# A change to a kernel

A Trainium2 kernel in raw Bass. Each change is traced through the code before it is run; then its result is given, and at the end why.

## The inputs

From the reference program:

~~~python
kernel_name = 'mk_seq_preln_d1_jaxref_r4_ec02d0'
~~~

The reference program's inputs, by name, type and shape:

~~~text
L0_attn_x: float32 [8, 1024, 256]
L0_attn_w_qkv: float32 [768, 256]
L0_attn_w_out: float32 [256, 256]
L0_attn_b_out: float32 [256]
L0_ffn_norm1_w: float32 [256]
L0_ffn_norm2_w: float32 [256]
L0_ffn_Wq: float32 [256, 256]
L0_ffn_Wdkv: float32 [128, 256]
L0_ffn_Wuk: float32 [256, 128]
L0_ffn_Wuv: float32 [256, 128]
L0_ffn_Wo: float32 [256, 256]
L0_ffn_ln_g: float32 [128]
L0_ffn_ln_b: float32 [128]
L0_ffn_gate_w: float32 [4, 256]
L0_ffn_gate_b: float32 [4]
L0_ffn_W1: float32 [4, 1024, 256]
L0_ffn_b1: float32 [4, 1024]
L0_ffn_W2: float32 [4, 256, 1024]
L0_ffn_b2: float32 [4, 256]
~~~

## The kernel

This version passes the check below. Parts that the changes do not touch are left out, as marked.

~~~python
from contextlib import ExitStack
import concourse.bass as bass
from concourse import mybir
P = 128
D = 256
HEADS, HD = 16, 16
LAT = 128
EXPERTS, HID = 4, 1024
B, T = 8, 1024
TT = T // P
DC = D // P
HC = HID // P
HALF = 512
GROUP = 4
GROUPS = HEADS // GROUP
VC = P // GROUP
PARTS = 3
TERMS = [(0, 0), (1, 0), (2, 0), (0, 1), (1, 1), (0, 2)]
STACK = len(TERMS) * HD
SCALE = 1.0 / 4.0
MASKED = -1e30
SLOTS = 3
F32 = mybir.dt.float32
BF16 = mybir.dt.bfloat16
ALU = mybir.AluOpType
ACT = mybir.ActivationFunctionType
AX_X = mybir.AxisListType.X
STEPS = []
# ... lines 29 to 32 left out
NSTEP = len(STEPS)
NALL = GROUPS * NSTEP
# ... lines 35 to 41 left out
        half = STEPS[i][0]
# ... lines 43 to 58 left out
def closes(s):
    i = s % NSTEP
    return i == NSTEP - 1 or STEPS[i + 1][0] != STEPS[i][0]
UNITS = [("q", 0), ("k", 0), ("q", 1), ("k", 1)]
NU = len(UNITS)
SCHED = [attention_schedule(0), attention_schedule(1)]
def plan_slots():
    uses = [("xt", 0, c) for c in range(DC)]
    uses += [("proj", 0, 0), ("proj", 0, 1)]
    for u in range(NU):
        uses.append(("swap", 0, u))
        if u + 2 < NU:
            uses.append(("proj", 0, u + 2))
    uses += [("v", 0, h) for h in range(2)]
    uses += [x for x in SCHED[0] if x[0] in ("num", "den")]
    uses += [("yt", 0, c) for c in range(DC)] + [("op", 0, h) for h in range(2)]
    uses += [("xt", 1, c) for c in range(DC)]
    uses += [("lat",), ("proj", 1, 0), ("proj", 1, 2), ("lt",), ("swap", 1, 0), ("swap", 1, 2)]
    uses += [("proj", 1, 1), ("proj", 1, 3), ("swap", 1, 1), ("swap", 1, 3)]
    uses += [("v", 1, h) for h in range(2)]
    uses += [x for x in SCHED[1] if x[0] in ("num", "max")]
    uses += [("yt", 1, c) for c in range(DC)] + [("op", 1, h) for h in range(2)]
    uses += [("xt", 2, c) for c in range(DC)]
    uses += [("gate",), ("oht",)] + [("b2", h) for h in range(2)]
    for e in range(EXPERTS):
        uses += [("h", e, h, n) for h in range(2) for n in range(HC // 2)]
        uses += [("y", e, h) for h in range(2)]
    return {key: n for n, key in enumerate(uses)}
ORDER = [[0, 1, 2, 3], [0, 2, 1, 3]]
SLOT = plan_slots()
BANK = {x: n for n, x in enumerate(x for a in range(2) for x in SCHED[a] if x[0] in ("ot", "mx"))}
HALVES = {x: n for n, x in enumerate(("pv", a, s) for a in range(2) for s in range(NALL) if closes(s))}
def jobs_before(a, n, rotated):
    return 2 * n + rotated if a == 0 else 2 * NU + n
def build(nc, x, wqkv, wout, bout, norms, wq, wdkv, wuk, wuv, wo, lnp, gate, gate_b, w1, b1, w2, b2,
          cos, sin, perm, ident_f, ident_b, mask_b, out):
    scratch = nc.dram_tensor("head_parts", (6, HEADS, PARTS, HD, T), BF16, kind="Internal").ap()
    max_scratch = nc.dram_tensor("max_parts", (2, PARTS, GROUP, T), BF16, kind="Internal").ap()
    with ExitStack() as ctx:
        def sb(name, shape, dt=F32):
            return ctx.enter_context(nc.sbuf_tensor(name, shape, dt))
        def sem(name):
            return ctx.enter_context(nc.semaphore(name))
        slots = [ctx.enter_context(nc.psum_tensor(f"slot{i}", [P, 2 * HALF], F32)) for i in range(SLOTS)]
        o_bank = ctx.enter_context(nc.psum_tensor("o_bank", [P, HALF], F32))
        t_bank = ctx.enter_context(nc.psum_tensor("t_bank", [P, HALF], F32))
# ... lines 105 to 113 left out
        gate_b_sb = sb("gate_b_sb", [P, EXPERTS])
        norms_sb = sb("norms_sb", [P, 2, DC])
        ln_sb = sb("ln_sb", [P, 2])
        b1_sb = sb("b1_sb", [P, EXPERTS, HC])
        b2_sb = sb("b2_sb", [EXPERTS, D])
        cos_sb = sb("cos_sb", [P, 2, T])
        sin_sb = sb("sin_sb", [P, 2, T])
        perm_sb = sb("perm_sb", [P, 2, P])
        idf = sb("idf", [P, P])
        idb = sb("idb", [P, P], BF16)
        mask_sb = sb("mask_sb", [P, 2, P], BF16)
        xs = sb("xs", [P, TT, D])
        xn = sb("xn", [P, TT, D])
        zs = sb("zs", [P, TT, D])
        xt = sb("xt", [P, DC, T])
        tmp = sb("tmp", [P, 4 * T])
# ... lines 130 to 135 left out
        plain = sb("plain", [P, 2, 2, GROUP * T], BF16)
        turned = sb("turned", [P, 2, 2, GROUP * T], BF16)
        prob = sb("prob", [P, 2, GROUP * HALF])
# ... lines 139 to 149 left out
        top = sb("top", [P, TT])
        onehot = sb("onehot", [P, TT, EXPERTS])
        oht = sb("oht", [EXPERTS, T])
        hidden = [prob[:, :, :].rearrange("p a n -> p (a n)"), tmp[:, :]]
        expert = [plain[:, i].rearrange("p a n -> p (a n)").bitcast(F32) for i in range(2)]
        s_const = sem("s_const")
        values_padded = sem("values_padded")
        ones_written = sem("ones_written")
# ... lines 158 to 163 left out
        normed = sem("normed")
# ... lines 165 to 168 left out
        onehot_ready = sem("onehot_ready")
        parts_out = [sem(f"parts_out{i}") for i in range(2)]
        stack_in = [sem(f"stack_in{i}") for i in range(2)]
        pv_done = sem("pv_done")
# ... lines 173 to 177 left out
        max_out = sem("max_out")
        max_in = [sem(f"max_in{i}") for i in range(2)]
        xr_done = sem("xr_done")
        w_landed = [sem(f"w_landed{i}") for i in range(2)]
        out_done = sem("out_done")
        in_loop = ([x_landed, v_step, var_ready, std_ready, normed, bias_added, cos_done,
                    rot_done, split_done, onehot_ready, pv_done, o_filled, o_drained, t_filled, t_drained,
                    max_split, max_out, xr_done, out_done] + slot_filled + slot_drained
                   + parts_out + stack_in + max_in + w_landed)
        def filled(eng, key):
            n = SLOT[key]
            eng.wait_ge(slot_filled[n % SLOTS], n // SLOTS + 1)
            return slots[n % SLOTS]
        def wait_drained(eng, key):
            n = SLOT[key]
            eng.wait_ge(slot_drained[n % SLOTS], n // SLOTS + 1)
        def drained(key):
            return slot_drained[SLOT[key] % SLOTS]
        consts = [(wqkv_sb, wqkv), (wout_sb, wout), (wq_sb, wq), (wdkv_sb, wdkv), (wuk_sb, wuk), (wuv_sb, wuv),
                  (wo_sb, wo), (gate_sb, gate), (bout_sb, bout), (gate_b_sb, gate_b), (norms_sb, norms),
                  (ln_sb, lnp), (b1_sb, b1), (b2_sb, b2), (cos_sb, cos), (sin_sb, sin), (perm_sb, perm),
                  (idf, ident_f), (idb, ident_b), (mask_sb, mask_b)]
        with nc.Block(no_gpsimd_drain=True) as block:
            @block.sync
            def _(sp):
                for dst, src in consts:
                    sp.dma_start(dst[:], src).then_inc(s_const, 16)
                sp.wait_ge(s_const, 16 * len(consts))
            @block.vector
            def _(dve):
                nc.vector.memset(vs[:], 0.0).then_inc(values_padded, 1)
                dve.wait_ge(values_padded, 1)
                nc.vector.memset(vs[:, :, :, HD:HD + 1], 1.0).then_inc(values_padded, 1)
                dve.wait_ge(values_padded, 2)
            @block.gpsimd
            def _(pool):
                for par in range(2):
                    nc.gpsimd.memset(turned[STACK:STACK + PARTS, par, 1, :], 1.0).then_inc(ones_written, 1)
                pool.wait_ge(ones_written, 2)
        with nc.Fori(0, B, 1) as b:
            with nc.Block(no_gpsimd_drain=True) as block:
                x_b = x[bass.ds(b, 1)].rearrange("b (t p) d -> p (b t) d", p=P)
                out_b = out[bass.ds(b, 1)].rearrange("b (t p) d -> p (b t) d", p=P)
                @block.sync
                def _(sp):
                    sp.dma_start(xs[:], x_b).then_inc(x_landed, 16)
                    def store_parts(a, n, rotated):
                        tensor, blk = UNITS[ORDER[a][n]]
                        job = jobs_before(a, n, rotated)
                        row = 4 * a + 2 * rotated * (1 - a) + (tensor == "k")
                        sp.wait_ge(split_done, job + 1)
                        for t in range(PARTS):
                            sp.dma_start(scratch[row, 8 * blk:8 * blk + 8, t],
                                         parts[:, job % 2, t, :]).then_inc(parts_out[job % 2], 16)
                    def load_stack(dst, row, g, side, par):
                        h0 = GROUP * g
                        at = 0
# ... lines 235 to 240 left out
                    def load_group(a, g):
                        par = g % 2
                        if a == 0:
                            if g >= 2:
                                sp.wait_ge(pv_done, NSTEP * (g - 1))
                            for par_out in range(2):
                                sp.wait_ge(parts_out[par_out], 16 * PARTS * (2 if g < 2 else 4))
                            for side in range(2):
                                load_stack(plain[:, par, side], side, g, side, par)
                                load_stack(turned[:, par, side], 2 + side, g, side, par)
                        else:
                            sp.wait_ge(pv_done, NSTEP * (GROUPS + g - 1))
                            for par_out in range(2):
                                sp.wait_ge(parts_out[par_out], 16 * PARTS * 6)
                            for side in range(2):
                                load_stack(turned[:, par, side], 4 + side, g, side, par)
# ... lines 257 to 263 left out
                        store_parts(0, n, 1)
                    load_group(0, 2)
                    load_group(0, 3)
                    def load_expert(e):
                        sp.dma_start(expert[e % 2][:, 0:DC * HID], w1[e]).then_inc(w_landed[e % 2], 16)
                        sp.dma_start(expert[e % 2][:, DC * HID:], w2[e]).then_inc(w_landed[e % 2], 16)
                    sp.wait_ge(pv_done, NALL)
                    load_expert(0)
                    load_expert(1)
                    for n in range(4):
                        store_parts(1, n, 1)
                    def move_max(g):
                        par = g % 2
                        sp.wait_ge(max_split, g + 1)
                        for t in range(PARTS):
                            sp.dma_start(max_scratch[par, t].rearrange("j (r n) -> (j r) n", n=P),
                                         mpart[:, t, :]).then_inc(max_out, 16)
                        sp.wait_ge(max_out, 16 * PARTS * (g + 1))
                        sp.dma_start(turned[STACK:STACK + PARTS, par, 0, :].rearrange("p (h n) -> p h n", h=GROUP),
                                     max_scratch[par]).then_inc(max_in[par], 16)
                    load_group(1, 0)
                    load_group(1, 1)
# ... lines 286 to 288 left out
                    move_max(2)
                    load_group(1, 3)
                    move_max(3)
                    for e in range(2, EXPERTS):
                        wait_drained(sp, ("y", e - 2, 1))
                        load_expert(e)
                    for h in range(2):
                        wait_drained(sp, ("y", EXPERTS - 1, h))
                    sp.dma_start(out_b, xs[:]).then_inc(out_done, 16)
                    sp.wait_ge(out_done, 16)
                @block.tensor
                def _(pe):
                    def take(key):
                        n = SLOT[key]
                        if n >= SLOTS:
                            pe.wait_ge(slot_drained[n % SLOTS], n // SLOTS)
                        return slots[n % SLOTS]
                    def give(key, ins):
                        ins.then_inc(slot_filled[SLOT[key] % SLOTS], 1)
                    def transposes(key, src):
                        slot = take(key)
                        for t in range(TT):
                            last = nc.tensor.transpose(slot[:, t * P:(t + 1) * P], src(t), idf[:])
                        give(key, last)
# ... lines 313 to 363 left out
                    def head(buf, par, side, j, rows):
                        return buf[0:rows, par, side, j * T:(j + 1) * T]
# ... lines 366 to 505 left out
                    give(("gate",), last)
                    pe.wait_ge(onehot_ready, 1)
                    slot = take(("oht",))
                    for t in range(TT):
                        last = nc.tensor.transpose(slot[0:EXPERTS, t * P:(t + 1) * P], onehot[:, t, :], idf[:])
                    give(("oht",), last)
                    wait_drained(pe, ("oht",))
                    for h in range(2):
                        slot = take(("b2", h))
                        for i in range(4):
                            t = 4 * h + i
                            last = nc.tensor.matmul(slot[:, i * D:(i + 1) * D], oht[:, t * P:(t + 1) * P], b2_sb[:],
                                                    start=True, stop=True)
                        give(("b2", h), last)
                    for e in range(EXPERTS):
                        pe.wait_ge(w_landed[e % 2], 32 * (e // 2 + 1))
                        for h in range(2):
                            cols = slice(h * HALF, (h + 1) * HALF)
                            for n in range(HC // 2):
                                slot = take(("h", e, h, n))
                                for k in range(2):
                                    at = (2 * n + k) * P
                                    for c in range(DC):
                                        last = nc.tensor.matmul(slot[:, k * HALF:(k + 1) * HALF],
                                                                expert[e % 2][:, c * HID + at:c * HID + at + P],
                                                                xt[:, c, cols], start=c == 0, stop=c == DC - 1)
                                give(("h", e, h, n), last)
                        for h in range(2):
                            wait_drained(pe, ("h", e, h, HC // 2 - 1))
                            slot = take(("y", e, h))
                            for i in range(4):
                                for n in range(HC):
                                    at = DC * HID + n * D
                                    last = nc.tensor.matmul(slot[:, i * D:(i + 1) * D],
                                                            hidden[h][:, n * HALF + i * P:n * HALF + (i + 1) * P],
                                                            expert[e % 2][:, at:at + D], start=n == 0, stop=n == HC - 1)
                            give(("y", e, h), last)
                @block.scalar
                def _(act):
                    def roots(n):
                        act.wait_ge(var_ready, n)
                        nc.scalar.activation(t8[:, 1, :], t8[:, 0, :], ACT.Sqrt).then_inc(std_ready, 1)
                    def evacuate_q(a, n):
                        u = ORDER[a][n]
                        if n >= 2:
                            filled(act, ("swap", a, ORDER[a][n - 2]))
                            act.wait_ge(cos_done, NU * a + n - 1)
                            if a == 0:
                                act.wait_ge(split_done, jobs_before(0, n - 2, 0) + 1)
                        slot = filled(act, ("proj", a, u))
                        nc.scalar.activation(qs[n % 2], slot[:], ACT.Copy).then_inc(drained(("proj", a, u)), 1)
                    def evacuate_v(a):
                        for h in range(2):
                            slot = filled(act, ("v", a, h))
                            nc.scalar.activation(vs[:, 4 * h:4 * h + 4, :, 0:HD],
                                                 slot[:].rearrange("p (t h d) -> p t h d", t=4, h=HEADS),
                                                 ACT.Copy).then_inc(drained(("v", a, h)), 1)
# ... lines 563 to 587 left out
                    slot = filled(act, ("yt", 0, 0))
                    nc.scalar.activation(xt[:, 0, :], slot[:], ACT.Copy).then_inc(drained(("yt", 0, 0)), 1)
                    roots(2)
                    roots(3)
                    slot = filled(act, ("xt", 1, 0))
                    nc.scalar.activation(xt[:, 0, :], slot[:], ACT.Copy,
                                         scale=norms_sb[:, 0, 0:1]).then_inc(drained(("xt", 1, 0)), 1)
                    roots(4)
                    for n in range(NU):
# ... lines 597 to 599 left out
                    slot = filled(act, ("yt", 1, 0))
                    nc.scalar.activation(xt[:, 0, :], slot[:], ACT.Copy).then_inc(drained(("yt", 1, 0)), 1)
                    roots(5)
                    slot = filled(act, ("xt", 2, 0))
                    nc.scalar.activation(xt[:, 0, :], slot[:], ACT.Copy,
                                         scale=norms_sb[:, 1, 0:1]).then_inc(drained(("xt", 2, 0)), 1)
                    for e in range(EXPERTS):
                        for h in range(2):
                            if e >= 1:
                                filled(act, ("y", e - 1, h))
                            for n in range(HC // 2):
                                slot = filled(act, ("h", e, h, n))
                                for k in range(2):
                                    at = 2 * n + k
                                    ins = nc.scalar.activation(hidden[h][:, at * HALF:(at + 1) * HALF],
                                                               slot[:, k * HALF:(k + 1) * HALF], ACT.Relu,
                                                               bias=b1_sb[:, e, at:at + 1])
                                ins.then_inc(drained(("h", e, h, n)), 1)
                @block.gpsimd
                def _(pool):
                    pool.wait_ge(normed, 1)
                    nc.gpsimd.tensor_tensor(xs[:], xs[:], bout_sb[:].unsqueeze(1).to_broadcast([P, TT, D]),
                                            ALU.add).then_inc(bias_added, 1)
                    def cosines(a, n):
                        u = ORDER[a][n]
                        wait_drained(pool, ("proj", a, u))
                        if NU * a + n >= 1:
                            pool.wait_ge(rot_done, NU * a + n)
                        nc.gpsimd.tensor_tensor(cosq, qs[n % 2], cos_sb[:, a, :], ALU.mult).then_inc(cos_done, 1)
                    for n in range(NU):
                        cosines(0, n)
                    for n in range(NU):
                        cosines(1, n)
                @block.vector
                def _(dve):
                    steps = [0]
                    def link(ins):
                        steps[0] += 1
                        ins.then_inc(v_step, 1)
                        dve.wait_ge(v_step, steps[0])
                    def token_stats(src):
                        for t in range(TT):
                            ins = nc.vector.bn_stats(stats[:, t, :], src(t))
                        link(ins)
                        for t in range(TT):
                            ins = nc.vector.bn_aggr(mv[:, t, :], stats[:, t, :])
                        link(ins)
                    def inverse_root(n, src, eps, dst):
                        nc.vector.tensor_scalar(t8[:, 0, :], src, eps, None, ALU.add).then_inc(var_ready, 1)
                        dve.wait_ge(std_ready, n)
                        link(nc.vector.reciprocal(dst, t8[:, 1, :]))
# ... lines 651 to 661 left out
                    def plain_parts(n):
                        wait_drained(dve, ("proj", 0, ORDER[0][n]))
                        split(0, n, 0, qs[n % 2])
# ... lines 665 to 714 left out
                    def residual(dst, key, h):
                        slot = filled(dve, key)
                        part = dst[:, 4 * h:4 * h + 4, :].rearrange("p t d -> p (t d)")
                        nc.vector.tensor_tensor(part, slot[:], part, ALU.add).then_inc(drained(key), 1)
                        wait_drained(dve, key)
# ... lines 720 to 727 left out
                    nc.vector.tensor_copy(xt[:, 1, :], slot[:]).then_inc(drained(("xt", 0, 1)), 1)
# ... lines 729 to 783 left out
                    nc.vector.tensor_tensor(logits[:], slot[:, 0:TT * EXPERTS].rearrange("p (t e) -> p t e", e=EXPERTS),
                                            gate_b_sb[:].unsqueeze(1).to_broadcast([P, TT, EXPERTS]),
                                            ALU.add).then_inc(drained(("gate",)), 1)
                    wait_drained(dve, ("gate",))
                    link(nc.vector.reduce_max(top[:], logits[:], AX_X))
                    link(nc.vector.tensor_tensor(onehot[:], logits[:], top[:].unsqueeze(2).to_broadcast([P, TT, EXPERTS]),
                                                 ALU.is_ge))
                    link(nc.vector.tensor_copy(top[:], onehot[:, :, 0]))
                    for e in range(1, EXPERTS):
                        ins = nc.vector.tensor_tensor(onehot[:, :, e], onehot[:, :, e], top[:], ALU.is_gt)
                        if e < EXPERTS - 1:
                            link(ins)
                            link(nc.vector.tensor_tensor(top[:], top[:], onehot[:, :, e], ALU.max))
                    ins.then_inc(onehot_ready, 1)
                    dve.wait_ge(onehot_ready, 1)
                    slot = filled(dve, ("oht",))
                    nc.vector.tensor_copy(oht[:], slot[0:EXPERTS, :]).then_inc(drained(("oht",)), 1)
                    dve.wait_ge(xr_done, 1)
                    for h in range(2):
                        residual(xs, ("b2", h), h)
                    for e in range(EXPERTS):
                        for h in range(2):
                            slot = filled(dve, ("y", e, h))
                            for i in range(4):
                                t = 4 * h + i
                                ins = nc.vector.scalar_tensor_tensor(
                                    out=xs[:, t, :], in0=slot[:, i * D:(i + 1) * D], scalar=onehot[:, t, e:e + 1],
                                    in1=xs[:, t, :], op0=ALU.mult, op1=ALU.add)
                                if i < 3:
                                    continue
                                ins.then_inc(drained(("y", e, h)), 1)
                            wait_drained(dve, ("y", e, h))
            for s in in_loop:
                nc.sync.sem_clear(s)
            nc.all_engine_barrier()
def kernel(L0_attn_x, L0_attn_w_qkv, L0_attn_w_out, L0_attn_b_out, L0_ffn_norm1_w, L0_ffn_norm2_w, L0_ffn_Wq,
# ... lines 820 to 825 left out
    def chunked(w):
        w = np.asarray(w)
        return np.ascontiguousarray(w.T.reshape(-1, P, w.shape[0]).transpose(1, 0, 2))
    def columns(v):
        v = np.asarray(v)
        v = v.reshape(*v.shape[:-1], -1, P)
        return np.ascontiguousarray(np.moveaxis(v, -1, 0))
    def every_partition(v):
        return np.ascontiguousarray(np.broadcast_to(np.asarray(v), (P, np.asarray(v).shape[-1])))
    f32 = np.float32
    half = HD // 2
# ... lines 837 to 846 left out
    cos = np.stack([np.cos(angle0), np.cos(angle1)], 1).astype(f32)
    sin = np.stack([np.sin(angle0) * sign0, np.sin(angle1) * sign1], 1).astype(f32)
    perm = np.zeros((P, 2, P), f32)
# ... lines 850 to 852 left out
    at = np.arange(P)
    keys_first = np.where(at[:, None] > at[None, :], MASKED, 0.0)
    mask = np.stack([keys_first, keys_first.T], 1)
    W1, W2 = np.asarray(L0_ffn_W1), np.asarray(L0_ffn_W2)
    arrays = {
        "x": np.asarray(L0_attn_x),
        "wqkv": chunked(L0_attn_w_qkv), "wout": chunked(L0_attn_w_out), "bout": every_partition(L0_attn_b_out),
# ... lines 860 to 862 left out
        "lnp": np.ascontiguousarray(np.stack([np.asarray(L0_ffn_ln_g), np.asarray(L0_ffn_ln_b)], 1)),
        "gate": chunked(L0_ffn_gate_w), "gate_b": every_partition(L0_ffn_gate_b),
        "w1": np.stack([chunked(W1[e]).reshape(P, -1) for e in range(EXPERTS)]),
        "b1": columns(L0_ffn_b1),
        "w2": np.stack([chunked(W2[e]).reshape(P, -1) for e in range(EXPERTS)]),
        "b2": np.asarray(L0_ffn_b2),
        "cos": cos, "sin": sin, "perm": perm,
        "ident_f": ident, "ident_b": ident.astype(ml_dtypes.bfloat16), "mask_b": mask.astype(ml_dtypes.bfloat16),
    }
    nc = bacc.Bacc("TRN2", target_bir_lowering=False, num_devices=1)
    args = {}
    for name, a in arrays.items():
        arrays[name] = a = np.ascontiguousarray(a)
        args[name] = nc.dram_tensor("in_" + name, a.shape, mybir.dt.from_np(a.dtype), kind="ExternalInput").ap()
    out = nc.dram_tensor("out_x", (B, T, D), F32, kind="ExternalOutput").ap()
# ... lines 878 to 881 left out
~~~

## The check

Each version is built for the chip and then run in the instruction-level simulator with its race detector on. The run must end, and the outputs must be finite and agree with the reference within bounds. A version can fail by a data race, a semaphore race, a deadlock, NaN or inf, wrong values, a read of memory that it has not written, or a refusal by the build. The simulator fills memory that was never written with NaN and refuses most reads of bytes that still belong to an earlier tile.

## Change 1, to the kernel above

~~~diff
--- before.py
+++ after.py
@@ -20,7 +20,12 @@
 SCALE = 1.0 / 4.0
 MASKED = -1e30
 SLOTS = 3
+UNROLL = 17
+TILES = -(-(B * TT + EXPERTS - 1) // UNROLL) * UNROLL
+GATHERED = 4
 F32 = mybir.dt.float32
+I32 = mybir.dt.int32
+U32 = mybir.dt.uint32
 BF16 = mybir.dt.bfloat16
 ALU = mybir.AluOpType
 ACT = mybir.ActivationFunctionType
@@ -80,9 +85,6 @@
     uses += [("yt", 1, c) for c in range(DC)] + [("op", 1, h) for h in range(2)]
     uses += [("xt", 2, c) for c in range(DC)]
     uses += [("gate",), ("oht",)] + [("b2", h) for h in range(2)]
-    for e in range(EXPERTS):
-        uses += [("h", e, h, n) for h in range(2) for n in range(HC // 2)]
-        uses += [("y", e, h) for h in range(2)]
     return {key: n for n, key in enumerate(uses)}
 ORDER = [[0, 1, 2, 3], [0, 2, 1, 3]]
 SLOT = plan_slots()
@@ -91,7 +93,15 @@
 def jobs_before(a, n, rotated):
     return 2 * n + rotated if a == 0 else 2 * NU + n
 def build(nc, x, wqkv, wout, bout, norms, wq, wdkv, wuk, wuv, wo, lnp, gate, gate_b, w1, b1, w2, b2,
-          cos, sin, perm, ident_f, ident_b, mask_b, out):
+          cos, sin, perm, ident_f, ident_b, mask_b, before, starts, tile_ids, token_ids, no_token, zero_row, out):
+    rows = nc.dram_tensor("rows", (B * T + 1, 2 * D), F32, kind="Internal").ap()
+    chosen = nc.dram_tensor("chosen", (B, P, TT, EXPERTS), F32, kind="Internal").ap()
+    build_sequences(nc, x, wqkv, wout, bout, norms, wq, wdkv, wuk, wuv, wo, lnp, gate, gate_b, b2,
+                    cos, sin, perm, ident_f, ident_b, mask_b, rows, chosen)
+    build_experts(nc, rows, chosen, norms, w1, b1, w2, ident_f, before, starts, tile_ids, token_ids, no_token,
+                  zero_row, out)
+def build_sequences(nc, x, wqkv, wout, bout, norms, wq, wdkv, wuk, wuv, wo, lnp, gate, gate_b, b2,
+                    cos, sin, perm, ident_f, ident_b, mask_b, rows, chosen):
     scratch = nc.dram_tensor("head_parts", (6, HEADS, PARTS, HD, T), BF16, kind="Internal").ap()
     max_scratch = nc.dram_tensor("max_parts", (2, PARTS, GROUP, T), BF16, kind="Internal").ap()
     with ExitStack() as ctx:
@@ -114,7 +124,6 @@
         gate_b_sb = sb("gate_b_sb", [P, EXPERTS])
         norms_sb = sb("norms_sb", [P, 2, DC])
         ln_sb = sb("ln_sb", [P, 2])
-        b1_sb = sb("b1_sb", [P, EXPERTS, HC])
         b2_sb = sb("b2_sb", [EXPERTS, D])
         cos_sb = sb("cos_sb", [P, 2, T])
         sin_sb = sb("sin_sb", [P, 2, T])
@@ -150,8 +159,6 @@
         top = sb("top", [P, TT])
         onehot = sb("onehot", [P, TT, EXPERTS])
         oht = sb("oht", [EXPERTS, T])
-        hidden = [prob[:, :, :].rearrange("p a n -> p (a n)"), tmp[:, :]]
-        expert = [plain[:, i].rearrange("p a n -> p (a n)").bitcast(F32) for i in range(2)]
         s_const = sem("s_const")
         values_padded = sem("values_padded")
         ones_written = sem("ones_written")
@@ -178,12 +185,11 @@
         max_out = sem("max_out")
         max_in = [sem(f"max_in{i}") for i in range(2)]
         xr_done = sem("xr_done")
-        w_landed = [sem(f"w_landed{i}") for i in range(2)]
         out_done = sem("out_done")
         in_loop = ([x_landed, v_step, var_ready, std_ready, normed, bias_added, cos_done,
                     rot_done, split_done, onehot_ready, pv_done, o_filled, o_drained, t_filled, t_drained,
                     max_split, max_out, xr_done, out_done] + slot_filled + slot_drained
-                   + parts_out + stack_in + max_in + w_landed)
+                   + parts_out + stack_in + max_in)
         def filled(eng, key):
             n = SLOT[key]
             eng.wait_ge(slot_filled[n % SLOTS], n // SLOTS + 1)
@@ -195,7 +201,7 @@
             return slot_drained[SLOT[key] % SLOTS]
         consts = [(wqkv_sb, wqkv), (wout_sb, wout), (wq_sb, wq), (wdkv_sb, wdkv), (wuk_sb, wuk), (wuv_sb, wuv),
                   (wo_sb, wo), (gate_sb, gate), (bout_sb, bout), (gate_b_sb, gate_b), (norms_sb, norms),
-                  (ln_sb, lnp), (b1_sb, b1), (b2_sb, b2), (cos_sb, cos), (sin_sb, sin), (perm_sb, perm),
+                  (ln_sb, lnp), (b2_sb, b2), (cos_sb, cos), (sin_sb, sin), (perm_sb, perm),
                   (idf, ident_f), (idb, ident_b), (mask_sb, mask_b)]
         with nc.Block(no_gpsimd_drain=True) as block:
             @block.sync
@@ -217,7 +223,8 @@
         with nc.Fori(0, B, 1) as b:
             with nc.Block(no_gpsimd_drain=True) as block:
                 x_b = x[bass.ds(b, 1)].rearrange("b (t p) d -> p (b t) d", p=P)
-                out_b = out[bass.ds(b, 1)].rearrange("b (t p) d -> p (b t) d", p=P)
+                rows_b = rows[0:B * T].rearrange("(b t p) c -> b p t c", b=B, p=P)[bass.ds(b, 1)].rearrange("b p t c -> (b p) t c")
+                chosen_b = chosen[bass.ds(b, 1)].rearrange("b p t e -> (b p) t e")
                 @block.sync
                 def _(sp):
                     sp.dma_start(xs[:], x_b).then_inc(x_landed, 16)
@@ -264,12 +271,6 @@
                         store_parts(0, n, 1)
                     load_group(0, 2)
                     load_group(0, 3)
-                    def load_expert(e):
-                        sp.dma_start(expert[e % 2][:, 0:DC * HID], w1[e]).then_inc(w_landed[e % 2], 16)
-                        sp.dma_start(expert[e % 2][:, DC * HID:], w2[e]).then_inc(w_landed[e % 2], 16)
-                    sp.wait_ge(pv_done, NALL)
-                    load_expert(0)
-                    load_expert(1)
                     for n in range(4):
                         store_parts(1, n, 1)
                     def move_max(g):
@@ -289,13 +290,14 @@
                     move_max(2)
                     load_group(1, 3)
                     move_max(3)
-                    for e in range(2, EXPERTS):
-                        wait_drained(sp, ("y", e - 2, 1))
-                        load_expert(e)
+                    sp.wait_ge(normed, 3)
+                    sp.dma_start(rows_b[:, :, 0:D], xn[:]).then_inc(out_done, 16)
+                    sp.wait_ge(onehot_ready, 1)
+                    sp.dma_start(chosen_b, onehot[:]).then_inc(out_done, 16)
                     for h in range(2):
-                        wait_drained(sp, ("y", EXPERTS - 1, h))
-                    sp.dma_start(out_b, xs[:]).then_inc(out_done, 16)
-                    sp.wait_ge(out_done, 16)
+                        wait_drained(sp, ("b2", h))
+                    sp.dma_start(rows_b[:, :, D:2 * D], xs[:]).then_inc(out_done, 16)
+                    sp.wait_ge(out_done, 48)
                 @block.tensor
                 def _(pe):
                     def take(key):
@@ -517,29 +519,6 @@
                             last = nc.tensor.matmul(slot[:, i * D:(i + 1) * D], oht[:, t * P:(t + 1) * P], b2_sb[:],
                                                     start=True, stop=True)
                         give(("b2", h), last)
-                    for e in range(EXPERTS):
-                        pe.wait_ge(w_landed[e % 2], 32 * (e // 2 + 1))
-                        for h in range(2):
-                            cols = slice(h * HALF, (h + 1) * HALF)
-                            for n in range(HC // 2):
-                                slot = take(("h", e, h, n))
-                                for k in range(2):
-                                    at = (2 * n + k) * P
-                                    for c in range(DC):
-                                        last = nc.tensor.matmul(slot[:, k * HALF:(k + 1) * HALF],
-                                                                expert[e % 2][:, c * HID + at:c * HID + at + P],
-                                                                xt[:, c, cols], start=c == 0, stop=c == DC - 1)
-                                give(("h", e, h, n), last)
-                        for h in range(2):
-                            wait_drained(pe, ("h", e, h, HC // 2 - 1))
-                            slot = take(("y", e, h))
-                            for i in range(4):
-                                for n in range(HC):
-                                    at = DC * HID + n * D
-                                    last = nc.tensor.matmul(slot[:, i * D:(i + 1) * D],
-                                                            hidden[h][:, n * HALF + i * P:n * HALF + (i + 1) * P],
-                                                            expert[e % 2][:, at:at + D], start=n == 0, stop=n == HC - 1)
-                            give(("y", e, h), last)
                 @block.scalar
                 def _(act):
                     def roots(n):
@@ -603,18 +582,6 @@
                     slot = filled(act, ("xt", 2, 0))
                     nc.scalar.activation(xt[:, 0, :], slot[:], ACT.Copy,
                                          scale=norms_sb[:, 1, 0:1]).then_inc(drained(("xt", 2, 0)), 1)
-                    for e in range(EXPERTS):
-                        for h in range(2):
-                            if e >= 1:
-                                filled(act, ("y", e - 1, h))
-                            for n in range(HC // 2):
-                                slot = filled(act, ("h", e, h, n))
-                                for k in range(2):
-                                    at = 2 * n + k
-                                    ins = nc.scalar.activation(hidden[h][:, at * HALF:(at + 1) * HALF],
-                                                               slot[:, k * HALF:(k + 1) * HALF], ACT.Relu,
-                                                               bias=b1_sb[:, e, at:at + 1])
-                                ins.then_inc(drained(("h", e, h, n)), 1)
                 @block.gpsimd
                 def _(pool):
                     pool.wait_ge(normed, 1)
@@ -801,18 +768,267 @@
                     dve.wait_ge(xr_done, 1)
                     for h in range(2):
                         residual(xs, ("b2", h), h)
-                    for e in range(EXPERTS):
-                        for h in range(2):
-                            slot = filled(dve, ("y", e, h))
-                            for i in range(4):
-                                t = 4 * h + i
-                                ins = nc.vector.scalar_tensor_tensor(
-                                    out=xs[:, t, :], in0=slot[:, i * D:(i + 1) * D], scalar=onehot[:, t, e:e + 1],
-                                    in1=xs[:, t, :], op0=ALU.mult, op1=ALU.add)
-                                if i < 3:
-                                    continue
-                                ins.then_inc(drained(("y", e, h)), 1)
-                            wait_drained(dve, ("y", e, h))
+            for s in in_loop:
+                nc.sync.sem_clear(s)
+            nc.all_engine_barrier()
+def build_experts(nc, rows, chosen, norms, w1, b1, w2, ident_f, before, starts, tile_ids, token_ids, no_token,
+                  zero_row, out):
+    table = nc.dram_tensor("token_of_slot", (P * TILES, 1), U32, kind="Internal").ap()
+    out_rows = out.rearrange("b t d -> (b t) d")
+    NT = B * TT
+    with ExitStack() as ctx:
+        def sb(name, shape, dt=F32):
+            return ctx.enter_context(nc.sbuf_tensor(name, shape, dt))
+        def sem(name):
+            return ctx.enter_context(nc.semaphore(name))
+        def pb(name, shape):
+            return ctx.enter_context(nc.psum_tensor(name, shape, F32))
+        h_ps = pb("h_ps", [P, HID])
+        ht_ps = pb("ht_ps", [P, HC, P])
+        y_ps = [pb(f"y_ps{i}", [P, HALF]) for i in range(2)]
+        x_ps = [pb(f"x_ps{i}", [P, HALF]) for i in range(2)]
+        w1_sb = sb("w1_sb", [P, EXPERTS, DC * HID])
+        w2_sb = sb("w2_sb", [P, EXPERTS, HC * D])
+        b1_sb = sb("b1_sb", [P, EXPERTS, HID])
+        norms_sb = sb("norms2_sb", [P, 2, DC])
+        idf = sb("idf2", [P, P])
+        before_sb = sb("before_sb", [P, 2, P])
+        starts_sb = sb("starts_sb", [P, NT])
+        tile_ids_sb = sb("tile_ids_sb", [P, TILES])
+        token_ids_sb = sb("token_ids_sb", [P, NT], U32)
+        oh = sb("oh", [P, NT, EXPERTS])
+        upto = [sb(f"upto{i}", [P, NT, EXPERTS]) for i in range(2)]
+        slot_of = sb("slot_of", [P, NT, EXPERTS])
+        passed = sb("passed", [P, EXPERTS, NT])
+        tiles = sb("tiles", [P, EXPERTS])
+        ends = sb("ends", [P, EXPERTS])
+        first = sb("first", [P, EXPERTS])
+        slot_f = sb("slot_f", [P, NT])
+        slot_i = sb("slot_i", [P, NT], I32)
+        slot_lo = sb("slot_lo", [P, NT], I32)
+        slot_hi = sb("slot_hi", [P, NT], I32)
+        place = sb("place", [P, NT], U32)
+        tile_expert_f = sb("tile_expert_f", [P, TILES])
+        tile_expert = sb("tile_expert", [P, TILES], I32)
+        tokens = sb("tokens", [P, TILES], U32)
+        now = sb("now", [P, UNROLL], U32)
+        xg = sb("xg", [P, GATHERED, 2 * D])
+        xgt = sb("xgt", [P, 2, DC * P])
+        hs = sb("hs", [P, 2, HID])
+        hst = sb("hst", [P, 2, HC, P])
+        yo = sb("yo", [P, GATHERED, D])
+        s_const = sem("s_const2")
+        w_landed = sem("w_landed")
+        table_cleared = sem("table_cleared")
+        ranked = sem("ranked")
+        d_step = sem("d_step")
+        placed = sem("placed")
+        scattered = sem("scattered")
+        tokens_in = sem("tokens_in")
+        experts_ready = sem("experts_ready")
+        now_ready = sem("now_ready")
+        gathered = [sem(f"gathered{i}") for i in range(GATHERED)]
+        stored = [sem(f"stored{i}") for i in range(GATHERED)]
+        x_turned = sem("x_turned")
+        x_drained = sem("x_drained")
+        h_made = sem("h_made")
+        h_drained = sem("h_drained")
+        h_turned = sem("h_turned")
+        ht_drained = sem("ht_drained")
+        y_made = sem("y_made")
+        y_added = sem("y_added")
+        consts = [(norms_sb, norms), (idf, ident_f), (before_sb, before), (starts_sb, starts),
+                  (tile_ids_sb, tile_ids), (token_ids_sb, token_ids)]
+        with nc.Block() as block:
+            @block.sync
+            def _(sp):
+                for dst, src in consts:
+                    sp.dma_start(dst[:], src).then_inc(s_const, 16)
+                sp.dma_start(oh[:].rearrange("p (b t) e -> p b t e", b=B),
+                             chosen.rearrange("b p t e -> p b t e")).then_inc(s_const, 16)
+                sp.dma_start(table.rearrange("(p t) o -> p (t o)", p=P), no_token).then_inc(table_cleared, 16)
+                sp.dma_start(rows[B * T:B * T + 1], zero_row).then_inc(table_cleared, 16)
+                for e in range(EXPERTS):
+                    sp.dma_start(w1_sb[:, e], w1[e]).then_inc(w_landed, 16)
+                    sp.dma_start(w2_sb[:, e], w2[e]).then_inc(w_landed, 16)
+                sp.dma_start(b1_sb[:], b1).then_inc(w_landed, 16)
+                sp.wait_ge(scattered, 16 * NT)
+                sp.dma_start(tokens[:], table.rearrange("(p t) o -> p (t o)", p=P)).then_inc(tokens_in, 16)
+                sp.wait_ge(tokens_in, 16)
+                sp.wait_ge(w_landed, 16 * (2 * EXPERTS + 1))
+            @block.tensor
+            def _(pe):
+                pe.wait_ge(s_const, 16 * (len(consts) + 1))
+                oh_flat = oh[:].rearrange("p t e -> p (t e)")
+                nc.tensor.matmul(h_ps[:, 0:NT * EXPERTS], before_sb[:, 0, :], oh_flat, start=True, stop=True)
+                nc.tensor.matmul(h_ps[:, HALF:HALF + NT * EXPERTS], before_sb[:, 1, :], oh_flat,
+                                 start=True, stop=True).then_inc(ranked, 1)
+            @block.vector
+            def _(dve):
+                steps = [0]
+                def link(ins):
+                    steps[0] += 1
+                    ins.then_inc(d_step, 1)
+                    dve.wait_ge(d_step, steps[0])
+                dve.wait_ge(ranked, 1)
+                rank = h_ps[:, 0:NT * EXPERTS].rearrange("p (t e) -> p t e", e=EXPERTS)
+                total = h_ps[:, HALF:HALF + NT * EXPERTS].rearrange("p (t e) -> p t e", e=EXPERTS)
+                a, z = upto
+                link(nc.vector.tensor_copy(a[:], total))
+                n = 1
+                while n < NT:
+                    nc.vector.tensor_copy(z[:, 0:n, :], a[:, 0:n, :])
+                    link(nc.vector.tensor_tensor(z[:, n:, :], a[:, n:, :], a[:, 0:NT - n, :], ALU.add))
+                    a, z = z, a
+                    n *= 2
+                link(nc.vector.tensor_tensor(passed[:], starts_sb[:].unsqueeze(1).to_broadcast([P, EXPERTS, NT]),
+                                             a[:, NT - 1, :].unsqueeze(2).to_broadcast([P, EXPERTS, NT]), ALU.is_lt))
+                link(nc.vector.reduce_sum(tiles[:], passed[:], AX_X))
+                link(nc.vector.tensor_copy(ends[:], tiles[:]))
+                for e in range(1, EXPERTS):
+                    link(nc.vector.tensor_tensor(ends[:, e:e + 1], ends[:, e - 1:e], tiles[:, e:e + 1], ALU.add))
+                link(nc.vector.tensor_tensor(first[:], ends[:], tiles[:], ALU.subtract))
+                link(nc.vector.tensor_scalar(first[:], first[:], float(P), None, ALU.mult))
+                link(nc.vector.tensor_tensor(slot_of[:], total, a[:], ALU.subtract))
+                link(nc.vector.tensor_tensor(slot_of[:], rank, slot_of[:], ALU.subtract))
+                link(nc.vector.tensor_tensor(slot_of[:], slot_of[:], first[:].unsqueeze(1).to_broadcast([P, NT, EXPERTS]),
+                                             ALU.add))
+                link(nc.vector.tensor_tensor(slot_of[:], slot_of[:], oh[:], ALU.mult))
+                link(nc.vector.reduce_sum(slot_f[:], slot_of[:], AX_X))
+                link(nc.vector.tensor_copy(slot_i[:], slot_f[:]))
+                link(nc.vector.tensor_scalar(slot_lo[:], slot_i[:], P - 1, None, ALU.bitwise_and))
+                link(nc.vector.tensor_scalar(slot_hi[:], slot_i[:], P.bit_length() - 1, None, ALU.logical_shift_right))
+                nc.vector.scalar_tensor_tensor(out=place[:], in0=slot_lo[:], scalar=float(TILES), in1=slot_hi[:],
+                                               op0=ALU.mult, op1=ALU.add).then_inc(placed, 1)
+                link(nc.vector.tensor_scalar(tile_expert_f[:], tile_ids_sb[:], ends[:, 0:1], None, ALU.is_ge))
+                for e in range(1, EXPERTS - 1):
+                    link(nc.vector.scalar_tensor_tensor(out=tile_expert_f[:], in0=tile_ids_sb[:], scalar=ends[:, e:e + 1],
+                                                        in1=tile_expert_f[:], op0=ALU.is_ge, op1=ALU.add))
+                nc.vector.tensor_copy(tile_expert[:], tile_expert_f[:]).then_inc(experts_ready, 1)
+                dve.wait_ge(experts_ready, 1)
+            @block.gpsimd
+            def _(pool):
+                pool.wait_ge(placed, 1)
+                pool.wait_ge(table_cleared, 32)
+                for t in range(NT):
+                    pool.indirect_dma_start(table, bass.IndirectOffsetOnAxis(ap=place[:, t:t + 1], axis=0),
+                                            token_ids_sb[:, t:t + 1], None).then_inc(scattered, 16)
+        in_loop = ([now_ready, x_turned, x_drained, h_made, h_drained, h_turned, ht_drained, y_made, y_added]
+                   + gathered + stored)
+        with nc.Fori(0, TILES // UNROLL, 1) as r:
+            with nc.Block() as block:
+                @block.gpsimd
+                def _(pool):
+                    def gather(k):
+                        if k >= GATHERED:
+                            pool.wait_ge(y_added, k - GATHERED + 1)
+                        pool.indirect_dma_start(
+                            xg[:, k % GATHERED, :], None, rows,
+                            bass.IndirectOffsetOnAxis(ap=now[:, k:k + 1], axis=0)).then_inc(gathered[k % GATHERED], 16)
+                    def store(k):
+                        pool.wait_ge(y_added, k + 1)
+                        pool.indirect_dma_start(
+                            out_rows, bass.IndirectOffsetOnAxis(ap=now[:, k:k + 1], axis=0),
+                            yo[:, k % GATHERED, :], None, bounds_check=B * T - 1,
+                            oob_is_err=False).then_inc(stored[k % GATHERED], 16)
+                    nc.gpsimd.tensor_copy(now[:], tokens[:, bass.ds(r * UNROLL, UNROLL)]).then_inc(now_ready, 1)
+                    pool.wait_ge(now_ready, 1)
+                    for k in range(GATHERED):
+                        gather(k)
+                    for k in range(UNROLL):
+                        store(k)
+                        if k + GATHERED < UNROLL:
+                            gather(k + GATHERED)
+                    for i in range(GATHERED):
+                        n = len(range(i, UNROLL, GATHERED))
+                        pool.wait_ge(stored[i], 16 * n)
+                @block.tensor
+                def _(pe):
+                    def turn_x(k):
+                        pe.wait_ge(gathered[k % GATHERED], 16 * (k // GATHERED + 1))
+                        if k >= 2:
+                            pe.wait_ge(x_drained, k - 1)
+                        for c in range(DC):
+                            last = nc.tensor.transpose(x_ps[k % 2][:, c * P:(c + 1) * P],
+                                                       xg[:, k % GATHERED, c * P:(c + 1) * P], idf[:])
+                        last.then_inc(x_turned, 1)
+                    def hidden(k, e):
+                        pe.wait_ge(x_drained, k + 1)
+                        if k >= 1:
+                            pe.wait_ge(h_drained, k)
+                        for half in range(2):
+                            for c in range(DC):
+                                w = w1_sb[:, bass.ds(e, 1), c * HID + half * HALF:c * HID + (half + 1) * HALF]
+                                last = nc.tensor.matmul(h_ps[:, half * HALF:(half + 1) * HALF],
+                                                        xgt[:, k % 2, c * P:(c + 1) * P],
+                                                        w.rearrange("p e n -> p (e n)"), start=c == 0, stop=c == DC - 1)
+                        last.then_inc(h_made, 1)
+                    def turn_h(k):
+                        pe.wait_ge(h_drained, k + 1)
+                        if k >= 1:
+                            pe.wait_ge(ht_drained, k)
+                        for c in range(HC):
+                            last = nc.tensor.transpose(ht_ps[:, c, :], hs[:, k % 2, c * P:(c + 1) * P], idf[:])
+                        last.then_inc(h_turned, 1)
+                    def outputs(k, e):
+                        pe.wait_ge(ht_drained, k + 1)
+                        if k >= 2:
+                            pe.wait_ge(y_added, k - 1)
+                        for c in range(HC):
+                            w = w2_sb[:, bass.ds(e, 1), c * D:(c + 1) * D]
+                            last = nc.tensor.matmul(y_ps[k % 2][:, 0:D], hst[:, k % 2, c, :],
+                                                    w.rearrange("p e n -> p (e n)"), start=c == 0, stop=c == HC - 1)
+                        last.then_inc(y_made, 1)
+                    experts = {}
+                    turn_x(0)
+                    for k in range(UNROLL + 1):
+                        if k < UNROLL:
+                            experts[k] = pe.value_load(tile_expert[0:1, bass.ds(r * UNROLL + k, 1)], min_val=0,
+                                                       max_val=EXPERTS - 1)
+                            if k + 1 < UNROLL:
+                                turn_x(k + 1)
+                            hidden(k, experts[k])
+                        if k >= 1:
+                            outputs(k - 1, experts[k - 1])
+                        if k < UNROLL:
+                            turn_h(k)
+                @block.scalar
+                def _(act):
+                    def move_x(k):
+                        act.wait_ge(x_turned, k + 1)
+                        if k >= 2:
+                            act.wait_ge(h_made, k - 1)
+                        for c in range(DC):
+                            ins = nc.scalar.activation(xgt[:, k % 2, c * P:(c + 1) * P], x_ps[k % 2][:, c * P:(c + 1) * P],
+                                                       ACT.Copy, scale=norms_sb[:, 1, c:c + 1])
+                        ins.then_inc(x_drained, 1)
+                    move_x(0)
+                    for k in range(UNROLL):
+                        if k + 1 < UNROLL:
+                            move_x(k + 1)
+                        act.wait_ge(h_turned, k + 1)
+                        if k >= 2:
+                            act.wait_ge(y_made, k - 1)
+                        nc.scalar.activation(hst[:, k % 2], ht_ps[:], ACT.Relu).then_inc(ht_drained, 1)
+                @block.vector
+                def _(dve):
+                    for k in range(UNROLL + 1):
+                        if k < UNROLL:
+                            e = dve.value_load(tile_expert[0:1, bass.ds(r * UNROLL + k, 1)], min_val=0,
+                                               max_val=EXPERTS - 1)
+                            dve.wait_ge(h_made, k + 1)
+                            if k >= 2:
+                                dve.wait_ge(h_turned, k - 1)
+                            nc.vector.tensor_tensor(hs[:, k % 2, :], h_ps[:],
+                                                    b1_sb[:, bass.ds(e, 1), :].rearrange("p e n -> p (e n)"),
+                                                    ALU.add).then_inc(h_drained, 1)
+                        if k >= 1:
+                            j = k - 1
+                            dve.wait_ge(y_made, j + 1)
+                            if j >= GATHERED:
+                                dve.wait_ge(stored[j % GATHERED], 16 * (j // GATHERED))
+                            nc.vector.tensor_tensor(yo[:, j % GATHERED, :], y_ps[j % 2][:, 0:D],
+                                                    xg[:, j % GATHERED, D:2 * D], ALU.add).then_inc(y_added, 1)
             for s in in_loop:
                 nc.sync.sem_clear(s)
             nc.all_engine_barrier()
@@ -853,6 +1069,9 @@
     at = np.arange(P)
     keys_first = np.where(at[:, None] > at[None, :], MASKED, 0.0)
     mask = np.stack([keys_first, keys_first.T], 1)
+    before = np.stack([at[:, None] < at[None, :], np.ones((P, P), bool)], 1).astype(f32)
+    NT = B * TT
+    token_ids = (at[:, None] + P * np.arange(NT)[None, :]).astype(np.uint32)
     W1, W2 = np.asarray(L0_ffn_W1), np.asarray(L0_ffn_W2)
     arrays = {
         "x": np.asarray(L0_attn_x),
@@ -863,9 +1082,12 @@
         "lnp": np.ascontiguousarray(np.stack([np.asarray(L0_ffn_ln_g), np.asarray(L0_ffn_ln_b)], 1)),
         "gate": chunked(L0_ffn_gate_w), "gate_b": every_partition(L0_ffn_gate_b),
         "w1": np.stack([chunked(W1[e]).reshape(P, -1) for e in range(EXPERTS)]),
-        "b1": columns(L0_ffn_b1),
+        "b1": np.broadcast_to(np.asarray(L0_ffn_b1), (P, EXPERTS, HID)),
         "w2": np.stack([chunked(W2[e]).reshape(P, -1) for e in range(EXPERTS)]),
         "b2": np.asarray(L0_ffn_b2),
+        "before": before, "starts": every_partition(np.arange(NT, dtype=f32) * P),
+        "tile_ids": every_partition(np.arange(TILES, dtype=f32)), "token_ids": token_ids,
+        "no_token": np.full((P, TILES), B * T, np.uint32), "zero_row": np.zeros((1, 2 * D), f32),
         "cos": cos, "sin": sin, "perm": perm,
         "ident_f": ident, "ident_b": ident.astype(ml_dtypes.bfloat16), "mask_b": mask.astype(ml_dtypes.bfloat16),
     }
~~~

### Trace

1. Hunks in order.
   - Constants: UNROLL 17, TILES = ceil(67/17)*17 = 68, GATHERED 4, and two integer dtypes.
   - `plan_slots` loses the h and y uses.
   - `build` makes the DRAM tensors `rows` (8193 x 512) and `chosen`, then calls two phases.
   - Phase one loses `b1_sb`, `hidden`, `expert`, `w_landed`, the expert loads and the expert loops on PE, ACT and DVE. SP stores xn, onehot and xs on `out_done`.
   - `build_experts` is new: a setup block (rank, scatter, table read) and a loop of four trips of 17 tiles, with 8 PSUM banks and its own semaphores.
   - Host: `before`, `starts`, `tile_ids`, `token_ids`, `no_token`, `zero_row`, and `b1` replicated.

2. Removed blocks and the waits that went with them. `sp.wait_ge(pv_done, NALL)` guarded the overwriting of `plain`. Does anything else lean on it? `load_group(1, g)` has its own wait, `NSTEP * (GROUPS + g - 1)`: g=0 needs 3*NSTEP, the end of group 2, the last user of parity 0; g=1 needs 4*NSTEP, the end of group 3. `store_parts` waits on `split_done`. The visible needs are met.

3. Phase-one stores. onehot goes out after `onehot_ready` 1, and its printed last write carries that increment. xs goes out after both b2 residuals are drained. xn goes out after `normed` 3. Is 3 the third norm? Three transposed inputs exist (xt 0, 1, 2), which fits, but the increments are in left-out lines. `out_done` is waited only at 48, the sum of three DMAs, so no partial count is consumed. The next trip cannot overwrite the sources before SP passes.

4. Row indexing. `rows_b` splits (b t p), so the row is 1024b + 128t + p. `token_ids` is p + 128*(8b+t), and `oh` puts b*TT+t on its middle axis. These agree. The size-1 axes merged in `"b p t c -> (b p) t c"` and `"p e n -> p (e n)"` have unequal strides (524288 against 128*512), but with a count of 1 the address set is unambiguous. The builder's view of it is not printed.

5. Space. PSUM: h_ps 2 banks, ht_ps 2, y_ps 2, x_ps 2, which is 8. SBUF: w1 and w2 32 KiB each, b1 16, xg, hs and hst 8 each, yo 4, the rest near 12, about 120 KiB of some 208. Each matmul output is at most 512 fp32 inside one bank.

6. Ranking arithmetic. `before[k,m]` is k<m, so the first matmul counts earlier partitions; the second, with ones, gives column totals. Both are 256 columns, in different banks, and `ranked` is on the later matmul; the Trainium skill's tensor-engine page has matmuls complete in program order. The prefix runs n = 1, 2, 4, 8, 16, 32. At n=1 the copy of `z[:, 0:1]` is unlinked; is it complete before the next trip reads it? The next instruction is a linked add on the same engine, whose queue the PSUM page calls strict FIFO, and the following reader starts after that add's completion. The two write disjoint columns. Closed.

7. slot = rank - (total - a) + 128*first, masked by onehot. tiles = number of t with 128t < count, which is a ceiling. At most 64+3 = 67 tiles are used of 68. place = lo*68 + hi, at most 127*68+66 = 8702, inside a table of 8704. Values stay below 2^24, so fp32 arithmetic is exact. `total` and `rank` are each the only PSUM input of their instruction. Expert id is a sum of three comparisons, 0 to 3.

8. Setup order. Scatter waits `placed` and `table_cleared` 32, so both DMAs (table fill and zero row) have landed. The 64 scatters share `scattered`, and SP waits for 1024, the full sum. Places are distinct, so no row is written twice. The tokens read follows, and `w_landed` 144 covers 9 loads. DVE and Pool inherit the constants through PE's wait of 16*7. Closed, given semaphores start at zero: phase one leaves `s_const` at 304, and whether a released semaphore is handed out again without clearing is not printed.

9. Gather buffers. gather(0..3) go without a wait; gather(4) waits `y_added` 1, after the DVE read of `xg[:, 0]` and, through y_made, after PE's transpose. turn_x(4) waits gathered[0] 32; only one gather per semaphore is in flight. store(0) waits y_added 1; DVE at j=4 waits stored[0] 16 before rewriting yo[0]. At j=16 it waits 64. The final Pool waits are 80, 64, 64, 64, matching 5, 4, 4, 4 stores. Token 8192 reads the zero row and is dropped by `bounds_check` 8191. Real tokens appear once, so concurrent stores touch different rows.

10. PE, ACT and DVE, first trips. PE: turn_x(0), turn_x(1), hidden(0), turn_h(0) after h_drained 1. k=1: turn_x(2) needs x_drained 1; hidden(1) needs x_drained 2 and h_drained 1; outputs(0) needs ht_drained 1; turn_h(1) needs h_drained 2. ACT: move_x(0), move_x(1), then hst(0); move_x(2) needs x_turned 3 and h_made 1. DVE at k=1 drains h before waiting for y_made 1, so turn_h(1) is not blocked.

11. Middle and last trips. k=3: turn_x(4) needs gather(4), which needs y_added 1 from DVE k=1; no cycle. hst at k needs y_made k-1, reached by outputs(k-2) on PE trip k-1. y_ps[k%2] waits y_added k-1. k=16: no turn_x(17), then hidden, outputs(15), turn_h(16). k=17: outputs(16), and DVE adds it. Each bank pair has a fill wait and a drain wait; no two engines meet in a bank.

12. Clears. Final values (17 for each stage count) are all waited on by some engine before it ends its block, so no increment is pending at `sem_clear`. The barrier precedes the next trip.

13. Values. norms index 1 scales the transposed xn as before; bias is added before transposing and Relu after; yo adds the residual that already holds b2. Stationary and moving shapes are [128,128] with 512 or 256 columns. `value_load` reads int32 written in the setup block.

14. No fault is found on the printed lines. The riskiest access is the indirect store to `out_rows`, closed by y_added k+1, the stored[] wait at j>=4 and unique token ids. Residual doubt lies in the unseen `normed` counts, semaphore reuse between phases, and how overlapping indirect writes are judged. The forecast is a pass.

Verdict before the run: it passes the check (chance of passing: 67 in 100).

### Result

The version failed with a semaphore race.

~~~text
SemaphoreRace: Pool (I-7443) drains, which waits for semaphore $145 gathered1 to reach 128, the software DGE's count for the DMAs it queued on it, but the semaphore is at 64 after being decremented or cleared without a dma_reset: on hardware Pool is still waiting (dma_reset the semaphore before clearing it).
~~~

## Trying a fix

Pool's drain expects `gathered1` at 128, the software DGE's running count, but finds 64. With `UNROLL = 17`, tiles 1, 5, 9 and 13 use it: 4 gathers, 64 per trip. After trip one `nc.sync.sem_clear(s)` zeroes it, because the change put `+ gathered + stored` into `in_loop`. Trip two brings the value to 64 and the queued total to 128, so the drain, likely the one that ends the plain `nc.Block()`, cannot finish. All eight semaphores share the slip; `scattered` is never cleared. Step 12 looked only for pending increments. A repair must leave these counts uncleared and keep every wait matched to them. Covering all 68 tiles in one static trip does so: the printed waits already count from zero, the drain is kept, and no new reset call is needed.

~~~diff
--- before.py
+++ after.py
@@ -21,5 +21,5 @@
 MASKED = -1e30
 SLOTS = 3
-UNROLL = 17
+UNROLL = 68
 TILES = -(-(B * TT + EXPERTS - 1) // UNROLL) * UNROLL
 GATHERED = 4
@@ -915,6 +915,6 @@
                                             token_ids_sb[:, t:t + 1], None).then_inc(scattered, 16)
         in_loop = ([now_ready, x_turned, x_drained, h_made, h_drained, h_turned, ht_drained, y_made, y_added]
-                   + gathered + stored)
-        with nc.Fori(0, TILES // UNROLL, 1) as r:
+                   )
+        for r in range(TILES // UNROLL):
             with nc.Block() as block:
                 @block.gpsimd
~~~

TILES stays 68, with one trip of 68 tiles. Each gathered and stored semaphore ends at 17*16 = 272, equal to its queued count, and is not cleared afterwards. The slot waits follow the same recurrence for later tiles, and `now` grows by only 204 bytes per partition. Risks are register use by 68 expert loads per engine, static offsets in `bass.ds`, and values that the first failure hid. A pass is likelier than not. Chance of passing: 77 in 100.

The patched version passed the check.

The run confirms that the check passes with the DMA semaphores uncleared and all tiles in one trip; it did not test `UNROLL = 68` apart from the list change, and the patched version was not run on a chip. The patch cures the fault: semaphore and queued count both end at 272. The sentence "A repair must leave these counts uncleared" was too strict: by the message, a `dma_reset` before the clear is another repair. It gives up the four-trip runtime loop for a longer instruction stream. Mending the Pool and DVE waits on `stored` and PE's on `gathered` with trip-scaled counts could have kept that loop, with the two lists out of the clear.

## Why change 1 failed

The deciding rule comes from the message: a software-DGE count survives a clear unless `dma_reset` precedes it. Once later DMAs are queued on it, as in trip two, the drain then compares the semaphore with everything queued since the start. The message says that on hardware Pool would still be waiting; that was not run on a chip. Before the change the loop that clears printed no DMA from Pool, and its block had `no_gpsimd_drain=True`.

The trace in hindsight. Step 12 stopped too early at "all waited on by some engine before it ends its block, so no increment is pending at `sem_clear`". That sentence holds, but the step assumed that a landed increment is all a clear must respect, and never asked who else keeps a count. It did not separate Pool's DMA semaphores from compute ones.

The printed lines showed a difference worth a question. The older loop's printed DMAs are issued by `sp`, while the new loop issues its own from `pool`, uses plain `nc.Block()` and makes four trips.

Step 12's 17 is right for the eight per-tile stage semaphores. Step 14 named the indirect store as riskiest and missed the clear. The patched version showed no second fault.

To carry over. When a change puts software-DGE DMAs inside a loop that clears semaphores, check whether Pool drains in that loop, and compare the count accumulated over two trips with the cleared value. Use `dma_reset` before the clear, or keep the semaphores running and match the waits to them: scale them by the trip, or cover all the work in one static trip.
